# A change to a kernel

A Trainium2 kernel in raw Bass. Each change is traced through the code before it is run; then its result is given, and at the end why.

## The inputs

From the reference program:

~~~python
kernel_name = 'mk_macaron_d2_jaxref_r8_4f1001'
~~~

The reference program's inputs, by name, type and shape:

~~~text
L0_attn_hidden_states: float32 [4, 1024, 256]
L0_attn_Wq: float32 [2048, 256]
L0_attn_bq: float32 [2048]
L0_attn_Wk: float32 [512, 256]
L0_attn_bk: float32 [512]
L0_attn_Wv: float32 [512, 256]
L0_attn_bv: float32 [512]
L0_attn_Wo: float32 [256, 2048]
L0_ffn_weight: float32 [256, 256]
L0_ffn_bias: float32 [256]
L1_attn_w_qkv: float32 [256, 6144]
L1_attn_w_out: float32 [2048, 256]
L1_ffn_Wr: float32 [256, 1]
L1_ffn_br: float32 [1]
L1_ffn_W1: float32 [256, 1024]
L1_ffn_b1: float32 [1024]
L1_ffn_W2: float32 [1024, 256]
L1_ffn_b2: float32 [256]
~~~

## The kernel

This version passes the check below. Parts that the changes do not touch are left out, as marked.

~~~python
import concourse.bass as bass
from concourse import mybir
from contextlib import ExitStack
F32 = mybir.dt.float32
F32R = mybir.dt.float32r
BF16 = mybir.dt.bfloat16
ALU = mybir.AluOpType
ACT = mybir.ActivationFunctionType
AX = mybir.AxisListType
P = 128
B, S, D = 4, 1024, 256
KT = D // P
TB = S // P
NT = B * TB
H, HD = 16, 128
KVH = 4
GQ = H // KVH
CH = 512
NC = S // CH
TC = CH // P
# ... lines 21 to 28 left out
def split3(nc, out, ah, al, bh, bl, start, stop):
    nc.tensor.matmul(out, al, bh, start=start, stop=False)
    nc.tensor.matmul(out, ah, bh, start=False, stop=False)
    return nc.tensor.matmul(out, ah, bl, start=False, stop=stop)
FIRST, MID, LAST, TAIL, AHEAD = "first", "mid", "last", "tail", "ahead"
class Shared:
    def __init__(self, nc, ctx):
        def sb(name, shape, dt):
            return ctx.enter_context(nc.sbuf_tensor(name, shape, dt))
        self.x = sb("x_resident", [P, NT, D], F32)
        self.ident = sb("ident", [P, P], F32)
# ... lines 40 to 52 left out
    def sem(self, name):
        self.sems.append(self.nc.alloc_semaphore(name=name))
        return self.sems[-1]
# ... lines 56 to 59 left out
def aggregate(nc, dve, sh, s_mv, g, n=TB, lo=0):
    hi = lo + n
    mean_e, m2_e, mean_o, m2_o = (sh.stats[:, lo:hi, i] for i in (1, 2, 4, 5))
    nc.vector.tensor_tensor(sh.agg[:, 0, lo:hi], mean_e, mean_o, ALU.subtract).then_inc(s_mv, 1)
# ... lines 64 to 74 left out
class Ln:
    def __init__(self, sh, tag):
        self.stats, self.mv, self.eps, self.rstd = (sh.sem(f"{tag}_{n}") for n in ("stats", "mv", "eps", "rstd"))
def ln_rstd(nc, pool, sh, ln, g, n=TB, lo=0):
    at = slice(lo, lo + n)
# ... lines 80 to 83 left out
SC = float(HD) ** -0.5
# ... lines 85 to 87 left out
ROUTED_JOBS = {10: ("R", 0), 11: ("R", 1), 30: ("G", 0), 31: ("T", 0), 32: ("T", 1), 33: ("M1", 0), 34: ("M1", 1),
               35: ("M1", 2), 36: ("M1", 3), 37: ("HX", 0), 39: ("HX", 1), 41: ("M2", 0), 43: ("M2", 1), 45: ("M2", 2),
               47: ("M2", 3), 50: ("SC", 0), 51: ("SC", 1), 52: ("SC", 2), 53: ("SC", 3)}
QUANT_JOBS = {10: ("QT", 0), 12: ("QT", 1), 13: ("QP", 0), 14: ("QP", 1), 15: ("QP", 2), 16: ("QP", 3)}
TURN_JOBS = {5: ("X", 0), 6: ("X", 1), 7: ("X", 2), 8: ("X", 3)}
# ... lines 93 to 99 stand in the diff
class Plan:
    def __init__(self, begin, end, rows, chain, tail, banks, own):
        self.rows, self.banks = rows, banks
        self.at, self.first, self.last = {}, {}, {}
        t = begin
        for kind, b, earliest in chain:
            t = max(t, earliest)
            jobs, count = STEPS[kind]
            for s in range(count):
                while s in jobs and len(rows(t)) > 1:
# ... lines 110 to 113 left out
        for kind, b in tail:
# ... lines 115 to 117 left out
        self.begin, self.end = begin, t + 1
# ... lines 119 to 124 left out
        self.place, self.claim, self.high, self.by_dve, self.by_act, self.taker = {}, {}, {}, {}, {}, []
# ... lines 126 to 134 left out
        self.at[t] = kind, b, s
        self.first.setdefault((kind, b), t)
        self.last[kind, b] = t
# ... lines 138 to 140 left out
        kind, b, s = self.at[t]
# ... lines 142 to 148 left out
        self.claim[key] = len(self.taker)
        if kind in HIGHS:
# ... lines 151 to 154 left out
    def made(self, kind, v, part):
        return self.place[kind, v, part] + 1
class Chain:
# ... lines 158 to 176 left out
        self.before = sb("before", [P, P], F32)
# ... lines 178 to 189 left out
        self.zero, self.one = self.cols[:, 0:1], self.cols[:, 1:2]
# ... lines 191 to 203 left out
    def begin(self, sh, tag, plan, ps_job, tile):
        def sem(name):
            return sh.sem(f"{tag}_{name}")
        self.plan, self.ps_job, self.tile, self.own_emptied = plan, ps_job, tile, {}
        self.ln = Ln(sh, tag)
        self.made, self.high, self.taken, self.took = (sem(n) for n in ("made", "high", "taken", "took"))
        self.xs_set, self.w_hi, self.w_lo = sem("xs"), sem("w_hi"), sem("w_lo")
        self.q_xn, self.q_amax, self.q_sc, self.q_rec, self.q_qm, self.q_qb, self.q_bias, self.q_add = (
            sem(f"q_{n}") for n in ("xn", "amax", "scale", "rec", "qm", "qb", "bias", "add"))
        self.f_xn, self.f_dot, self.f_l, self.f_half, self.f_add, self.f_nm, self.f_e, self.f_cmp = (
            sem(f"f_{n}") for n in ("xn", "dot", "l", "half", "add", "nm", "e", "cmp"))
        self.f_part, self.f_rank, self.f_hot, self.f_sel, self.f_es, self.f_zs, self.f_zi, self.f_wt = (
            sem(f"f_{n}") for n in ("part", "rank", "hot", "sel", "es", "zs", "zi", "wt"))
        self.f_g, self.f_gh, self.f_gl, self.f_oh = (sem(f"f_{n}") for n in ("g", "gh", "gl", "oh"))
        self.f_ol = sem("f_ol")
# ... lines 219 to 229 left out
def wait_emptied(pe, c, n):
    if n >= c.plan.banks:
        by, count = c.plan.taker[n - c.plan.banks]
        pe.wait_ge({"act": c.took, "dve": c.taken, **c.own_emptied}[by], count)
def claim(pe, c, kind, v, part):
    wait_emptied(pe, c, c.plan.claim[kind, v, part])
# ... lines 236 to 246 left out
        kind, b, s = c.plan.at[t]
        for part, steps in ((W1, W1_STEPS), (W2, W2_STEPS)):
# ... lines 249 to 257 left out
def split_mlp(nc, pool, c, part, v, src):
    hi, lo = weight_unit(c, part, v)
    f, m = v // 8, v % 8 // 2
    if part == W1:
        pool.wait_ge(c.made, c.plan.made("G", f, 0) if m < 2 else c.plan.made("M1", f, m - 2))
    else:
        pool.wait_ge(c.made, c.plan.made("HX", f, 1) if m == 0 else c.plan.made("M2", f, m - 1))
    n = mlp_split(part, v)
    nc.gpsimd.tensor_tensor(hi, src, c.zero.to_broadcast([P, D]), ALU.add).then_inc(c.w_hi, 1)
    pool.wait_ge(c.w_hi, n)
    nc.gpsimd.tensor_tensor(lo, src, hi.bitcast(F32), ALU.subtract).then_inc(c.w_lo, 1)
# ... lines 269 to 280 left out
def pool_background(nc, pool, sh, c, t):
    if t not in c.plan.at:
        return
    kind, b, s = c.plan.at[t]
# ... lines 285 to 287 left out
    if kind in QUANT:
        if s == 6:
            pool.wait_ge(c.q_xn, TB * (n + 1))
            at = c.group(b, 0, TB)
            nc.gpsimd.tensor_tensor(at, at, sh.bias_half[:].unsqueeze(1).to_broadcast([P, TB, D]), ALU.add).then_inc(c.q_bias, 1)
        if 14 <= s < 18:
            j = s - 14
            pool.wait_ge(c.q_bias, n + 1)
            pool.wait_ge(c.taken, c.plan.by_dve["QP", n, j])
            at = c.group(b, 2 * j, 2 * j + 2)
            nc.gpsimd.tensor_tensor(at, at, c.half, ALU.add).then_inc(c.q_add, 1)
    if kind in ROUTED and s in HALVES:
        i = HALVES.index(s)
        pool.wait_ge(c.f_half, 4 * n + i + 1)
        at = c.group(b, 2 * i, 2 * i + 2)
        nc.gpsimd.tensor_tensor(at, c.half, at, ALU.add).then_inc(c.f_add, 1)
def act_evict(nc, act, c, t):
    if not c.plan.job(t - 1):
        return
    kind, v, part = c.plan.job(t - 1)
    if kind in ("QP", "M2", "SC"):
        return
    act.wait_ge(c.made, c.plan.made(kind, v, part))
    src = c.bank(kind, v, part)
    if kind == "QT":
        nc.scalar.activation(c.qT[:, 4 * part:4 * part + 4].rearrange("p t k d -> p (t k d)"), src[:].bitcast(BF16),
                             ACT.Copy).then_inc(c.took, 1)
    elif kind == "X":
        nc.scalar.activation(c.xh[:, v % 2, :, PAIR // 2 * part:PAIR // 2 * (part + 1)],
                             src[:].rearrange("p (k t) -> p k t", k=KT), ACT.Copy).then_inc(c.high, 1)
    elif kind == "R":
        nc.scalar.activation(c.row[:, part * CH:(part + 1) * CH], src[:], ACT.Copy).then_inc(c.took, 1)
    elif kind == "G":
        act.wait_ge(c.f_add, 4 * v + 4)
        nc.scalar.activation(c.fh, src[:, 0:D].rearrange("p (k t) -> p k t", k=KT), ACT.Copy).then_inc(c.high, 1)
    elif kind == "T":
        nc.scalar.activation(c.hotT[:, 4 * part:4 * part + 4, :].rearrange("p t d -> p (t d)"), src[:],
                             ACT.Copy).then_inc(c.took, 1)
    elif kind == "M1":
        nc.scalar.activation(c.hid[:, part * D:(part + 1) * D], src[:, 0:D], ACT.Copy).then_inc(c.took, 1)
# ... lines 328 to 340 left out
    kind, b, s = c.plan.at[t]
    n = c.plan.no[kind, b]
    if kind in QUANT:
# ... lines 344 to 353 left out
    if kind in ROUTED:
# ... lines 355 to 369 left out
    kind, v, part = c.plan.job(t - 1)
    b = c.plan.at[t - 1][1]
    if kind in ACT_TAKES:
        return
    src = c.bank(kind, v, part)
    if kind in ("X", "G"):
# ... lines 376 to 424 left out
def dve_compare(nc, dve, c, n, q):
    j, what = divmod(q, 3)
    own = c.logit[:, j:j + 1]
# ... lines 428 to 437 left out
def dve_background(nc, dve, sh, c, t):
    if t not in c.plan.at:
        return
    kind, b, s = c.plan.at[t]
# ... lines 442 to 452 left out
    if kind in QUANT:
# ... lines 454 to 466 left out
    if kind in ROUTED:
# ... lines 468 to 498 left out
        if s in (38, 40):
            i = (s - 38) // 2
            dve.wait_ge(c.f_gh, 2 * n + i + 1)
            nc.vector.tensor_tensor(c.gl[:, 4 * i:4 * i + 4, :], c.g, c.gh[:, 4 * i:4 * i + 4, :].bitcast(F32),
                                    ALU.subtract).then_inc(c.f_gl, 1)
        if s == 49:
            dve.wait_ge(c.f_oh, n + 1)
            nc.vector.tensor_tensor(c.ofl, c.o[:], c.ofh.bitcast(F32), ALU.subtract).then_inc(c.f_ol, 1)
def pe_background(nc, pe, sh, c, t):
    if not c.plan.job(t):
        return
    kind, v, part = c.plan.job(t)
# ... lines 511 to 541 left out
        last = nc.tensor.matmul(out[:, D:D + TB], c.one.to_broadcast([P, P]), c.ex[:], start=True, stop=True)
# ... lines 543 to 545 left out
    elif kind == "M1":
        pe.wait_ge(c.w_lo, mlp_split(W1, 8 * v + 2 * part + 1))
        if part == 0:
            pe.wait_ge(c.taken, c.plan.by_dve["G", v, 0])
# ... lines 550 to 570 left out
    last.then_inc(c.made, 1)
class KvWeights:
    def __init__(self, nc, sh, ctx):
        def sb(name, shape, dt):
            return ctx.enter_context(nc.sbuf_tensor(f"li_{name}", shape, dt))
        self.hi, self.lo = (sb(f"wkv_{part}", [P, KT, 2 * KVH * HD], F32R) for part in ("hi", "lo"))
        self.bias = sb("bkv", [P, 2 * KVH * HD], F32)
def first_layer_phase(nc, sh, c, kv, a):
    with ExitStack() as ctx:
        def sb(name, shape, dt):
            return ctx.enter_context(nc.sbuf_tensor(f"qa_{name}", shape, dt))
        def sem(name):
            return sh.sem(f"qa_{name}")
# ... lines 584 to 601 left out
        s_w, s_id, s_v, s_wt, s_const, s_small, s_kv, s_kvh, s_kvl = (
            sem(n) for n in ("w", "ident", "w_chain", "w_turned", "const", "small", "kv", "kv_hi", "kv_lo"))
        s_st, s_mv, s_eps, s_rstd, s_xn, s_amax, s_sc, s_rec, s_qm, s_qb, s_t, s_qT, s_acc, s_y, s_yb, s_x = (sem(n) for n in (
            "stats", "mv", "eps", "rstd", "xn", "amax", "scale", "rec", "qm", "qb", "t", "qT", "acc", "y", "ybias", "x"))
        sh.x_in = [sem(f"x_in{b}") for b in range(B)]
# ... lines 607 to 611 left out
        def _(sp):
# ... lines 613 to 618 left out
            sp.dma_start(kv.bias[:], a["lin_kv_b"].partition_broadcast(P)).then_inc(s_small, 16)
# ... lines 620 to 627 left out
        def _(pool):
            nc.gpsimd.memset(sh.ident[:], 0.0).then_inc(s_id, 1)
# ... lines 630 to 642 left out
            for i in range(TB // 2):
                x = sh.x[:, 2 * i:2 * i + 2, :]
                nc.gpsimd.tensor_tensor(x, x, sh.bias_half[:].unsqueeze(1).to_broadcast([P, 2, D]), ALU.add).then_inc(s_yb, 1)
# ... lines 646 to 651 left out
        def _(dve):
# ... lines 653 to 676 left out
            for h in range(2):
# ... lines 678 to 681 left out
                nc.vector.tensor_reduce(amax[:, at], xn[:, at, :], AX.X, ALU.max, apply_absolute_value=True).then_inc(s_amax, 1)
# ... lines 683 to 686 left out
            dve.wait_ge(s_kvh, 1)
            nc.vector.tensor_tensor(wl, w_raw, wh.bitcast(F32), ALU.subtract).then_inc(s_kvl, 1)
# ... lines 689 to 697 left out
        def _(act):
            act.wait_ge(s_kv, 16)
            nc.scalar.activation(wh, w_raw, ACT.Copy).then_inc(s_kvh, 1)
            for j in range(TB + 1):
                if j < TB:
                    if j % 4 == 0:
                        act.wait_ge(s_rec, j // 4 + 1)
                    nc.scalar.activation(qm[:, j, :], xn[:, j, :], ACT.Copy, scale=rec[:, j:j + 1], bias=MAGIC).then_inc(s_qm, 1)
                if j >= 1:
                    act.wait_ge(s_qm, j)
                    nc.scalar.activation(qb[:, j - 1, :], qm[:, j - 1, :], ACT.Copy, bias=-MAGIC).then_inc(s_qb, 1)
# ... lines 709 to 732 left out
                                            start=(k == 0), stop=(k == KT - 1))
                if j % 2:
                    last.then_inc(s_acc, 1)
LAG = 2
LOOP = 2 * H
# ... lines 738 to 762 stand in the diff
    m = t - LAG
    if 0 <= m < LOOP * B:
        for j in range(3):
# ... lines 766 to 775 stand in the diff
        for kind, v, part in rows.get(t, []):
            if kind == "KV":
                kv_time[t] = len(kv_time), v, part
    made_time = {}
    for t in range(BEGIN, END + LAG):
        for kind, v, part in rows.get(t, []):
            if kind == "MADE":
                made_time[t] = 2 * v + part
    with ExitStack() as ctx:
        def sb(name, shape, dt):
            return ctx.enter_context(nc.sbuf_tensor(f"li_{name}", shape, dt))
        def pair(name, shape):
            return sb(f"{name}_hi", shape, F32R), sb(f"{name}_lo", shape, F32R)
        def sem(name):
            return sh.sem(f"li_{name}")
        xh, xl = c.xh, c.xl
        xs = sb("xn", [P, 2, PAIR], F32)
        wh, wl, bkv = kv.hi, kv.lo, kv.bias
        z = sb("z", [P, 3, 2 * PK], F32)
# ... lines 795 to 801 stand in the diff
        wo_raw = sb("wo_raw", [P, CH], F32)
        woh, wol = pair("wo", [P, CH])
        wq_raw = sb("wq_raw", [P, 2, KT * HD], F32)
        wqh, wql = pair("wq", [P, 2, KT * HD])
        wq_kept = nc.dram_tensor("li_wq_kept", (H, 2, P, KT * HD), F32).ap()
        wo_kept = nc.dram_tensor("li_wo_kept", (2 * KVH, 2, P, CH), F32).ap()
        bias_in = sb("bias_in", [P, H], F32)
        bias = sb("bias", [P, 2, H], F32)
        norm = sb("norm", [P, TC], F32)
        rnorm = sb("rnorm", [P, TC], F32)
# ... lines 812 to 822 stand in the diff
        s_wq_kept, s_wq_back = ([sem(f"{n}{i}") for i in range(2)] for n in ("wq_kept", "wq_back"))
        s_wo_kept, s_wo_back = sem("wo_kept"), sem("wo_back")
        s_q, s_uq, s_eq, s_f, s_ph, s_pl, s_y, s_norm, s_rn, s_x, s_y3, s_x3 = (sem(n) for n in (
            "q", "uq", "eq", "f", "ph", "pl", "y", "norm", "rn", "x", "y3", "x3"))
        s_raw = [sem("raw0"), sem("raw1")]
        s_split = sem("split")
# ... lines 829 to 836 stand in the diff
        def q_step(t):
            return 0 <= t < END
        def y_step(t):
            return LAG <= t < END + LAG
        def x_tile_of(m, j):
            return sh.x[:, m // LOOP * TB + m % 2 * TC + j, :]
        def ready(dve, kind, b):
            if kind == "QA":
                dve.wait_ge(sh.x_in[b], 16)
            if kind == "QB":
# ... lines 847 to 855 stand in the diff
                if hh >= 2:
                    sp.wait_ge(s_wql, hh - 1)
                sp.dma_start(wq_raw[:, hh % 2, :], a["lin_q_w"][hh, :, :]).then_inc(s_wq[hh % 2], 16)
            def keep_wq(hh):
                sp.wait_ge(s_wql, hh + 1)
                sp.dma_start(wq_kept[hh, 0], wqh[:, hh % 2, :].bitcast(F32)).then_inc(s_wq_kept[hh % 2], 16)
                sp.dma_start(wq_kept[hh, 1], wql[:, hh % 2, :].bitcast(F32)).then_inc(s_wq_kept[hh % 2], 16)
            def fetch_wq(hh):
                if hh == H:
                    sp.wait_ge(s_wq_kept[0], 32 * (H // 2))
                    sp.wait_ge(s_wq_kept[1], 32 * (H // 2))
                sp.wait_ge(s_q, 2 * hh - 2)
                sp.dma_start(wqh[:, hh % 2, :].bitcast(F32), wq_kept[hh % H, 0]).then_inc(s_wq_back[hh % 2], 16)
                sp.dma_start(wql[:, hh % 2, :].bitcast(F32), wq_kept[hh % H, 1]).then_inc(s_wq_back[hh % 2], 16)
# ... lines 870 to 878 left out
            def fetch_wo(i):
                if i == 2 * KVH:
                    sp.wait_ge(s_wo_kept, 32 * 2 * KVH)
                sp.wait_ge(c.made, made("MADE", (i - 1) // 2, (i - 1) % 2))
                sp.dma_start(woh[:].bitcast(F32), wo_kept[i % (2 * KVH), 0]).then_inc(s_wo_back, 16)
                sp.dma_start(wol[:].bitcast(F32), wo_kept[i % (2 * KVH), 1]).then_inc(s_wo_back, 16)
# ... lines 885 to 910 left out
        def _(pool):
            n = 0
            def split_wq(hh):
# ... lines 914 to 921 left out
                nc.gpsimd.tensor_tensor(wql[:, par, :], wq_raw[:, par, :], wqh[:, par, :].bitcast(F32),
                                        ALU.subtract).then_inc(s_wql, 1)
            pool.wait_ge(s_bias_in, 16)
            nc.gpsimd.tensor_tensor(bias[:, 0, :], c.zero.to_broadcast([P, H]), bias_in[:], ALU.subtract).then_inc(s_bias, 1)
            nc.gpsimd.tensor_tensor(bias[:, 1, :], bias_in[:], c.one.to_broadcast([P, H]), ALU.add).then_inc(s_bias, 1)
            split_wq(0)
            for t in range(BEGIN, plan.end):
                if q_step(t - 1):
                    k = t - 1
                    pool.wait_ge(s_ph, k + 1)
                    nc.gpsimd.tensor_tensor(pl[:, k % (LAG + 1), :], f[:, k % 2, :], ph[:, k % (LAG + 1), :].bitcast(F32),
                                            ALU.subtract).then_inc(s_pl, 1)
                if y_step(t - 1):
                    m = t - 1 - LAG
                    pool.wait_ge(s_y3, m + 1)
                    x = x_tile_of(m, 3)
                    nc.gpsimd.tensor_tensor(x, ybuf[:, m % 2, :], x, ALU.add).then_inc(s_x3, 1)
# ... lines 939 to 945 stand in the diff
                if made_time.get(t + 1, 2 * KVH) < 2 * KVH:
                    i = made_time[t + 1]
                    pool.wait_ge(s_woh, i + 1)
                    nc.gpsimd.tensor_tensor(wol[:], wo_raw[:], woh[:].bitcast(F32), ALU.subtract).then_inc(s_wol, 1)
                for part, v in mlp_pieces(c, t):
                    pool.wait_ge(s_raw[n % 2], 16 * (n // 2) + 16)
                    split_mlp(nc, pool, c, part, v, raw[:, n % 2, :])
                    nc.gpsimd.sem_inc(s_split, 1)
                    n += 1
                if t + 3 in NORM_FIRST:
                    ln_rstd(nc, pool, sh, ln, NORM_FIRST.index(t + 3), TB, TB)
                pool_background(nc, pool, sh, c, t)
        @block.scalar
        def _(act):
            def evict(t):
                for kind, v, part in rows.get(t - 1, []):
                    if kind == "KV":
                        continue
                    act.wait_ge(c.made, made(kind, v, part))
                    src = c.bank(kind, v, part)
# ... lines 966 to 991 stand in the diff
                    if t >= 2:
                        act.wait_ge(s_pl, t - 1)
                    nc.scalar.activation(f[:, t % 2, :], c.own_bank(("QUERY", t)), ACT.Relu, scale=-1.0,
                                         bias=bias[:, 0, t // 2 % H:t // 2 % H + 1]).then_inc(s_uq, 1)
                    act.wait_ge(s_uq, t + 1)
                    nc.scalar.activation(f[:, t % 2, :], f[:, t % 2, :], ACT.Exp, scale=-1.0).then_inc(s_eq, 1)
                if y_step(t):
                    act.wait_ge(s_y, t - LAG + 1)
                    if t > LAG:
                        act.wait_ge(s_rn, t - LAG)
                    for own, banks in out_banks(t - LAG):
                        last = nc.scalar.activation(norm[:, own], ps[:, banks, D], ACT.Copy, bias=ATT_EPS)
                    last.then_inc(s_norm, 1)
                if t - 1 in kv_time:
                    k, v, i = kv_time[t - 1]
                    act.wait_ge(c.taken, by_dve["KV", v, i])
                    nc.scalar.activation(ekk[:, k % 2, :], z[:, k % 3, 0:PK], ACT.Relu, scale=-1.0).then_inc(s_ek, 1)
                    act.wait_ge(s_ek, 2 * k + 1)
                    nc.scalar.activation(ekk[:, k % 2, :], ekk[:, k % 2, :], ACT.Exp, scale=-1.0).then_inc(s_ek, 1)
# ... lines 1011 to 1019 stand in the diff
                    act.wait_ge(s_rn, m + 1)
                    if m >= 2:
                        act.wait_ge(s_x3, m - 1)
                    nc.scalar.activation(ybuf[:, m % 2, :], c.own_bank(("OUT", m, 3))[:, 0:D], ACT.Copy, scale=rnorm[:, 3:4]).then_inc(s_y3, 1)
                if made_time.get(t + 1, 2 * KVH) < 2 * KVH:
                    i = made_time[t + 1]
                    act.wait_ge(s_wo, 16 * i + 16)
                    if i:
                        act.wait_ge(s_wo_kept, 32 * i)
                        act.wait_ge(c.made, made("MADE", (i - 1) // 2, (i - 1) % 2))
                    nc.scalar.activation(woh[:], wo_raw[:], ACT.Copy).then_inc(s_woh, 1)
        @block.vector
        def _(dve):
            def evict(t):
                for kind, v, part in rows.get(t - 1, []):
                    src = c.bank(kind, v, part)
                    if kind == "KV":
                        k = kv_time[t - 1][0]
                        dve.wait_ge(c.made, made(kind, v, part))
                        if k >= 3:
                            dve.wait_ge(s_kl, k - 2)
                        at = v % 2 * 2 * PK
                        nc.vector.tensor_tensor(z[:, k % 3, :], src[:], bkv[:, at:at + 2 * PK], ALU.add).then_inc(c.taken, 1)
                        continue
                    dve.wait_ge(c.high, high[kind, v, part])
                    if kind == "N":
# ... lines 1046 to 1058 stand in the diff
                                                ALU.subtract).then_inc(c.taken, 1)
            def normalise(t):
                for b, first in enumerate(NORM_FIRST):
                    s = t - first + 5
                    if 0 <= s < 3:
                        if s == 0 and b >= 1:
                            dve.wait_ge(c.q_add, 4 * plan.no["QA", b] + 4)
# ... lines 1066 to 1070 left out
                if t + 1 in NORM_AT:
# ... lines 1072 to 1074 left out
                    if part >= 2:
                        dve.wait_ge(c.made, made("N", b, part - 2))
                    elif b:
                        dve.wait_ge(c.made, made("N", b - 1, part + 2))
                    for j in range(2):
                        layernorm_tile(nc, sh, xs[:, part % 2, j * D:(j + 1) * D], sh.x[:, b * TB + 2 * part + j, :],
                                       TB + 2 * part + j).then_inc(s_xs, 1)
# ... lines 1082 to 1087 stand in the diff
                    zk = z[:, k % 3, 0:PK]
                    nc.vector.scalar_tensor_tensor(zk, zk, 1.0, ekk[:, k % 2, :], ALU.add, ALU.max).then_inc(s_phik, 1)
                normalise(t)
                dve_background(nc, dve, sh, c, t)
                if q_step(t):
                    dve.wait_ge(s_eq, t + 1)
                    nc.vector.scalar_tensor_tensor(f[:, t % 2, :], c.own_bank(("QUERY", t)), bias[:, 1, t // 2 % H:t // 2 % H + 1], f[:, t % 2, :],
                                                   ALU.add, ALU.max).then_inc(s_f, 1)
                if y_step(t):
                    m = t - LAG
# ... lines 1098 to 1103 left out
                    for j in range(3):
                        x = x_tile_of(m, j)
                        nc.vector.scalar_tensor_tensor(x, c.own_bank(("OUT", m, j))[:, 0:D], rnorm[:, j:j + 1], x, ALU.mult, ALU.add).then_inc(s_x, 1)
        @block.tensor
        def _(pe):
            def job(kind, v, part):
                out = claim(pe, c, kind, v, part)
                if kind == "N":
                    pe.wait_ge(s_xs, TB * v + 2 * part + 2)
                    for j in range(2):
                        for k in range(KT):
                            last = nc.tensor.transpose(out[:, k * 2 * P + j * P:k * 2 * P + (j + 1) * P],
                                                       xs[:, part % 2, j * D + k * P:j * D + (k + 1) * P], sh.ident[:])
                elif kind == "KV":
                    b, p = divmod(v, 2)
                    if p == 0 and part % 2 == 0:
                        pe.wait_ge(c.taken, by_dve["N", b, part // 2])
                    ts, ws = slice(part * P, (part + 1) * P), slice(p * 2 * PK, (p + 1) * 2 * PK)
# ... lines 1122 to 1138 stand in the diff
                    else:
# ... lines 1140 to 1146 stand in the diff
                        pe.wait_ge(s_wql, t // 2 + 1)
                    elif t % 2 == 0:
                        pe.wait_ge(s_wq_back[t // 2 % 2], 32 * (t // 2 // 2 - H // 2 + 1))
                    wait_emptied(pe, c, plan.claim["QUERY", t])
                    ts = slice((t % 2) * CH, (t % 2 + 1) * CH)
                    for k in range(KT):
                        ws = slice(k * HD, (k + 1) * HD)
                        last = split3(nc, c.own_bank(("QUERY", t)), wqh[:, t // 2 % 2, ws], wql[:, t // 2 % 2, ws],
                                      xh[:, t // LOOP % 2, k, ts], xl[:, t // LOOP % 2, k, ts], start=(k == 0), stop=(k == KT - 1))
                    last.then_inc(s_q, 1)
                if y_step(t):
                    m = t - LAG
                    head = m // 2 % H
                    pe.wait_ge(s_pl, m + 1)
                    if m % 4 == 0:
                        pe.wait_ge(c.taken, by_dve["MADE", m // LOOP * KVH + head // GQ, head // 2 % 2])
                    for j in range(TC):
                        wait_emptied(pe, c, plan.claim["OUT", m, j])
                        ts = slice(j * P, (j + 1) * P)
# ... lines 1166 to 1171 stand in the diff
UNITS = B * H
RING = 4
SLOTS = TB * UNITS
XS = 3
def head_jobs(u):
    own, nxt, last = 0 <= u < UNITS, u + 1 < UNITS, u >= 1
    if u < 0:
        return [(0, "K", 0, 0, False), (1, "K", 0, 1, False), (4, "V", 0, 0, False), (5, "Q", 0, 0, False),
                (6, "V", 0, 1, False), (7, "Q", 0, 1, False)]
    rows = []
    if nxt:
        rows += [(0, "K", u + 1, 0, False), (1, "K", u + 1, 1, False)]
    if u % 2 == 0 and own and u:
        rows += [(1, "V", u // 2, 1, True)]
    if last:
        rows += [(2, "Y", u - 1, 0, False), (3, "Y", u - 1, 1, False)]
# ... lines 1188 to 1202 left out
def attention_rows(heads, t):
    rows = []
# ... lines 1205 to 1218 left out
def attention_phase(nc, sh, c, a, out):
    WK, WQ, WV, WO = range(4)
    heads = {u: head_jobs(u) for u in range(-1, UNITS + 1)}
    plan = Plan(0, SLOTS + TB, lambda t: attention_rows(heads, t),
                [("QB", 1, 4), ("FA", 1, 0), ("X", 1, 0), ("QB", 2, 0), ("FA", 2, 0), ("X", 2, 0), ("FB", 0, TB * H + TB),
                 ("QB", 3, 0), ("FA", 3, 0), ("X", 3, 0), ("FB", 1, 2 * TB * H + TB), ("FB", 2, 3 * TB * H + TB)], [], 3, turns_at)
    made, high, by_dve, by_act = plan.made, plan.high, plan.by_dve, plan.by_act
    w_in = a["attn_w"]
    with ExitStack() as ctx:
        def sb(name, shape, dt):
            return ctx.enter_context(nc.sbuf_tensor(f"at_{name}", shape, dt))
        def pair(name, shape):
            return sb(f"{name}_hi", shape, F32R), sb(f"{name}_lo", shape, F32R)
        def sem(name):
            return sh.sem(f"at_{name}")
# ... lines 1234 to 1248 left out
        ps_job = [ctx.enter_context(nc.psum_tensor(f"at_ps_job{i}", [P, CH], F32)) for i in range(3)]
        s_spill, s_back = sem("spill"), sem("back")
        s_raw = [sem(f"raw{i}") for i in range(RING)]
        s_wh, s_split = [sem(f"wh{i}") for i in range(4)], sem("split")
        s_w = [sem(f"w{i}") for i in range(4)]
        s_score, s_max, s_exp, s_rinv = (sem(n) for n in ("score", "max", "exp", "rinv"))
        s_pT, s_ph, s_pl = (sem(n) for n in ("pT", "ph", "pl"))
        s_o, s_oh, s_ol = (sem(n) for n in ("o", "oh", "ol"))
        s_out = sem("out")
# ... lines 1258 to 1262 left out
        (f_w, f_whi, f_xn, f_dot, f_l, f_half, f_x, f_row, f_cmp, f_prank, f_rank, f_hot, f_peak, f_e, f_sel, f_es) = (sem(f"last_{n}") for n in (
            "w", "w_hi", "xn", "dot", "l", "half", "x", "row", "cmp", "prank", "rank", "hot", "peak", "e", "sel", "es"))
        (f_tA, f_hotT, f_got, f_fh, f_fl, f_z, f_zs, f_zi, f_wt, f_hid, f_hide, f_hx, f_g, f_gh, f_gl, f_m2, f_o, f_oh, f_ol, f_sc,
         f_out) = (sem(f"last_{n}") for n in (
# ... lines 1267 to 1285 left out
        def ready(dve, kind, b):
            if kind == "QB" and b == 3:
                dve.wait_ge(s_back, 16)
            if kind == "FB":
                dve.wait_ge(c.taken, by_dve["Y", b * H + H - 1, 3])
# ... lines 1291 to 1321 left out
        def _(sp):
# ... lines 1323 to 1327 left out
            for t in range(plan.begin, plan.end):
# ... lines 1329 to 1333 left out
                for b in range(B - 1):
                    if t == plan.last["FB", b]:
                        sp.wait_ge(c.taken, by_dve["SC", plan.no["FB", b], 3])
# ... lines 1337 to 1344 left out
            sp.wait_ge(s_out, 16 * (B - 1 + TB // 2))
        @block.gpsimd
        def _(pool):
            nil = c.zero.to_broadcast([P, D])
            nil3 = c.zero.unsqueeze(1).to_broadcast([P, KT, HD])
            n = 0
            def split(part, v):
                src, none = raw[:, n % RING, :], nil
                pool.wait_ge(s_raw[n % RING], 16 * (n // RING) + 16)
                if part in (W1, W2):
                    split_mlp(nc, pool, c, part, v, src)
                    nc.gpsimd.sem_inc(s_split, 1)
                    return
                if part in (LAST_W1, LAST_W2):
# ... lines 1359 to 1370 left out
                    nc.gpsimd.tensor_tensor(lo, src, hi.bitcast(F32), ALU.subtract).then_inc(f_w, 1)
                    pool.wait_ge(f_w, k)
                    nc.gpsimd.sem_inc(s_split, 1)
                    return
                if part == WV:
                    hi, lo = (w[:, :, (v % 2) * HD:(v % 2 + 1) * HD] for w in (wvh, wvl))
                    src, none = src.rearrange("p (k d) -> p k d", k=KT), nil3
                    if v >= 2:
                        pool.wait_ge(c.made, made("V", v // 2 - 1, 3))
                else:
                    at = min(part, 2)
                    hi, lo = wh[:, at, :], wl[:, at, :]
                    if v >= 1:
                        kind, last = {WK: ("K", 1), WQ: ("Q", 1), WO: ("Y", 3)}[part]
                        pool.wait_ge(c.made, made(kind, v - 1, last))
                nc.gpsimd.tensor_tensor(hi, src, none, ALU.add).then_inc(s_wh[part], 1)
                pool.wait_ge(s_wh[part], v + 1)
                nc.gpsimd.tensor_tensor(lo, src, hi.bitcast(F32), ALU.subtract).then_inc(s_w[part], 1)
                pool.wait_ge(s_w[part], v + 1)
                nc.gpsimd.sem_inc(s_split, 1)
# ... lines 1391 to 1480 left out
        def _(dve):
# ... lines 1482 to 1536 left out
            def last_compare(j, n):
                own = c.logit[:, j:j + 1]
# ... lines 1539 to 1778 left out
def build(nc, a, out):
    with ExitStack() as ctx:
        sh = Shared(nc, ctx)
        c = Chain(nc, sh, lambda name, shape, dt: ctx.enter_context(nc.sbuf_tensor(f"ch_{name}", shape, dt)))
        with ExitStack() as linear:
            kv = KvWeights(nc, sh, linear)
# ... lines 1785 to 1824 left out
~~~

## The check

Each version is built for the chip and then run in the instruction-level simulator with its race detector on. The run must end, and the outputs must be finite and agree with the reference within bounds. A version can fail by a data race, a semaphore race, a deadlock, NaN or inf, wrong values, a read of memory that it has not written, or a refusal by the build. The simulator fills memory that was never written with NaN and refuses most reads of bytes that still belong to an earlier tile. The race detector takes semaphore waits and drains, with what follows from them, as order. Queue order serves between TensorE's matmuls and transposes, except in the row-tile case below; on another engine it does not order a compute instruction's write after an earlier compute instruction's read, whatever the distance. It also counts as data races, when nothing orders them, two engines on one PSUM bank and 32-partition quadrant, reads included; two matmuls from different row tiles of one tiling mode into one bank and quadrant; and two Pool instructions in which different Q7 cores both read or both write the same 16 partitions, the cores being counted from each operand's start partition. A wait on an engine's compute instruction covers its earlier compute instructions. Most reads of SBUF or PSUM bytes last written under another tensor's name are refused, padding included.

## Change 1, to the kernel above

~~~diff
--- before.py
+++ after.py
@@ -93,7 +93,7 @@
 STEPS = {"QA": (QUANT_JOBS, 18), "QB": (QUANT_JOBS, 18), "FA": (ROUTED_JOBS, 55), "FB": (ROUTED_JOBS, 55), "X": (TURN_JOBS, 10)}
 QUANT, ROUTED = ("QA", "QB"), ("FA", "FB")
 ACT_TAKES = ("QT", "R", "T", "M1", "HX")
-HIGHS = ("K", "Q", "V", "X", "G", "N", "SUM", "TURN", "MADE")
+HIGHS = ("K", "Q", "V", "X", "G", "N", "TURN", "MADE")
 W1, W2 = "W1", "W2"
 LAST_W1, LAST_W2 = "LAST_W1", "LAST_W2"
 W1_STEPS, W2_STEPS = (31, 32, 34, 35), (40, 42, 44, 46)
@@ -738,25 +738,31 @@
 MW = D + 2
 KW = 2 * CH // 4
 PK = 2 * HD
-KROW = 2 * PK + 2
-NORM_FIRST = [-17] + [LOOP * (b - 1) + 11 for b in range(1, B)]
+CHUNK = HD + 2
+KROW = 4 * CHUNK
+KVR = 6
+BANKS = 7
+NORM_FIRST = [-17, 11] + [LOOP * (b - 1) + 1 for b in range(2, B)]
 NORM_AT = {first + 2 * part: (b, part) for b, first in enumerate(NORM_FIRST) for part in range(4)}
+def kv_steps(v):
+    b, p = divmod(v, 2)
+    if p == 0 and b < 2:
+        return [(LOOP - H - 1 if b else -H) + i for i in range(TB)]
+    return [LOOP * b + H * p - 23 + 2 * i for i in range(TB)]
 def linear_rows():
-    rows = {}
-    for b in range(B):
-        for p in range(2):
-            t = LOOP * b - H * (1 - p)
-            for i in range(TB):
-                rows.setdefault(t + i, []).append(("KV", 2 * b + p, i))
-            for j in range(2):
-                g = KVH * b + 2 * p + j
-                rows.setdefault(t + 11 + j, []).append(("SUM", g, 0))
-                rows.setdefault(t + 13 + j, []).append(("TURN", g, 0))
-                for i in range(2):
-                    rows.setdefault(t + 15 + 4 * j + 2 * i, []).append(("MADE", g, i))
+    rows, sums = {}, {}
+    for v in range(2 * B):
+        steps = kv_steps(v)
+        for i, t in enumerate(steps):
+            rows.setdefault(t, []).append(("KV", v, i))
+            sums[t + 5] = v, i
+        done = steps[-1] + 5
+        rows.setdefault(done + 2, []).append(("TURN", v, 0))
+        for i in range(4):
+            rows.setdefault(done + 4 + 2 * i, []).append(("MADE", 2 * v + i // 2, i % 2))
     for t, (b, part) in NORM_AT.items():
         rows.setdefault(t, []).append(("N", b, part))
-    return rows
+    return rows, sums
 def step_claims(t):
     if 0 <= t < LOOP * B:
         yield ("QUERY", t), "phi", t + 1
@@ -766,10 +772,10 @@
             yield ("OUT", m, j), "x", 3 * m + j + 1
         yield ("OUT", m, 3), "y3", m + 1
 def linear_attention_phase(nc, sh, c, kv, a):
-    rows = linear_rows()
+    rows, sums = linear_rows()
     BEGIN, END = NORM_FIRST[0] - 6, LOOP * B
     plan = Plan(BEGIN, END + LAG + 2, lambda t: rows.get(t, []),
-                [("QA", 1, -18), ("QA", 2, 0), ("QA", 3, 0), ("QB", 0, LOOP + LAG + 2), ("FA", 0, 0), ("X", 0, 3 * LOOP + 1)], [], 8, step_claims)
+                [("QA", 1, -18), ("QA", 2, 0), ("QA", 3, 0), ("QB", 0, LOOP + LAG + 2), ("FA", 0, 0), ("X", 0, 3 * LOOP + 1)], [], BANKS, step_claims)
     made, high, by_dve = plan.made, plan.high, plan.by_dve
     kv_time = {}
     for t in range(BEGIN, END):
@@ -795,7 +801,8 @@
         ekk = sb("ekk", [P, 2, PK], F32)
         f = sb("f", [P, 2, CH], F32)
         ph, pl = pair("phi", [P, LAG + 1, CH])
-        kvh, kvl = pair("kv", [P, TB, KROW])
+        nil = sb("nil", [P, P], F32R)
+        kvh, kvl = pair("kv", [P, KVR, KROW])
         kvs = sb("kvs", [P, 2, HD], F32)
         kvTh, kvTl = pair("kvT", [P, 2, HD])
         mh, ml = pair("m", [P, H, MW])
@@ -812,11 +819,12 @@
         ybuf = sb("ybuf", [P, 2, D], F32)
         raw = sb("raw", [P, 2, D], F32)
         ps = ctx.enter_context(nc.psum_tensor("li_ps", [P, 8, CH], F32))
-        c.begin(sh, "lc", plan, [ps[:, i, :] for i in range(8)], lambda b: TB * b)
+        c.begin(sh, "lc", plan, [ps[:, i, :] for i in range(BANKS)], lambda b: TB * b)
         c.first_x = 0
         ln = Ln(sh, "li")
         s_ones = sem("ones")
         s_xs, s_ek, s_phik, s_kvh, s_kl, s_kvs = (sem(n) for n in ("xs", "ek", "phik", "kvh", "kl", "kvs"))
+        s_tile, s_sum, s_den, s_sum_out = (sem(n) for n in ("tile", "sum", "den", "sum_out"))
         s_wo, s_woh, s_wol = (sem(n) for n in ("wo", "woh", "wol"))
         s_wq = [sem("wq0"), sem("wq1")]
         s_wqh, s_wql, s_bias_in, s_bias = (sem(n) for n in ("wqh", "wql", "bias_in", "bias"))
@@ -829,8 +837,8 @@
         c.own_emptied = {"phi": s_f, "x": s_x, "y3": s_y3}
         block = ctx.enter_context(nc.Block())
         def out_banks(m):
-            at = plan.claim["OUT", m, 0] % 8
-            n = min(TC, 8 - at)
+            at = plan.claim["OUT", m, 0] % BANKS
+            n = min(TC, BANKS - at)
             yield slice(0, n), slice(at, at + n)
             if n < TC:
                 yield slice(n, TC), slice(0, TC - n)
@@ -847,9 +855,13 @@
                 dve.wait_ge(s_x, 3 * LOOP)
                 dve.wait_ge(s_x3, LOOP)
         c.ready = ready
-        def old_sums(eng, v):
-            if v:
-                eng.wait_ge(c.made, made("SUM", 2 * v - 1, 0))
+        chunks = lambda kvx, k: kvx[:, k % KVR, :].rearrange("p (c w) -> p c w", c=4)
+        acc = ps[:, BANKS, :]
+        acc_window = [slice(2 * CHUNK, 2 * CHUNK + D), slice(KROW - D, KROW)]
+        acc_kv = [acc[:, 0:HD], acc[:, 2 * D - CHUNK:2 * D - 2]]
+        acc_den = [acc[:, HD:CHUNK], acc[:, 2 * D - 2:2 * D]]
+        def sums_end(t):
+            return sums[t][0] if t in sums and sums[t][1] == TB - 1 else None
         @block.sync
         def _(sp):
             def load_wq(hh):
@@ -939,7 +951,8 @@
                 if t - 3 in kv_time:
                     k, v, i = kv_time[t - 3]
                     pool.wait_ge(s_kvh, k + 1)
-                    nc.gpsimd.tensor_tensor(kvl[:, i, 0:2 * PK], z[:, k % 3, :], kvh[:, i, 0:2 * PK].bitcast(F32),
+                    nc.gpsimd.tensor_tensor(chunks(kvl, k)[:, :, 0:HD], z[:, k % 3, :].rearrange("p (c d) -> p c d", c=4),
+                                            chunks(kvh, k)[:, :, 0:HD].bitcast(F32),
                                             ALU.subtract).then_inc(s_kl, 1)
                 if t % 2 == 0 and 0 <= t < 2 * H - 2:
                     split_wq(t // 2 + 1)
@@ -966,26 +979,31 @@
                     if kind == "N":
                         nc.scalar.activation(xh[:, v % 2, :, 2 * P * part:2 * P * (part + 1)],
                                              src[:].rearrange("p (k t) -> p k t", k=KT), ACT.Copy).then_inc(c.high, 1)
-                    elif kind == "SUM":
-                        g = v % KVH
-                        nc.scalar.activation(kvs[:, g % 2, :], src[:, (g % 2) * HD:(g % 2 + 1) * HD], ACT.Copy).then_inc(s_kvs, 1)
-                        nc.scalar.activation(mh[:, GQ * g:GQ * (g + 1), D:MW], src[:, PK:PK + 2].unsqueeze(1).to_broadcast([P, GQ, 2]),
-                                             ACT.Copy).then_inc(c.high, 1)
                     elif kind == "TURN":
-                        nc.scalar.activation(kvTh[:, v % 2, :], src[:, 0:HD], ACT.Copy).then_inc(c.high, 1)
+                        nc.scalar.activation(kvTh[:].rearrange("p j d -> p (j d)"), src[:, 0:2 * HD], ACT.Copy).then_inc(c.high, 1)
                     else:
                         at = GQ * (v % KVH) + 2 * part
                         nc.scalar.activation(mh[:, at:at + 2, 0:D], src[:].rearrange("p (a d) -> p a d", a=2),
                                              ACT.Copy).then_inc(c.high, 1)
-            for t in range(TB):
-                nc.scalar.activation(kvh[:, t, 2 * PK:KROW], c.one.to_broadcast([P, 2]), ACT.Copy).then_inc(s_ones, 1)
-                nc.scalar.activation(kvl[:, t, 2 * PK:KROW], c.zero.to_broadcast([P, 2]), ACT.Copy).then_inc(s_ones, 1)
+            nc.scalar.activation(nil[:], c.zero.to_broadcast([P, P]), ACT.Copy).then_inc(s_ones, 1)
+            for k in range(KVR):
+                for j in (2, 3):
+                    nc.scalar.activation(chunks(kvh, k)[:, j, HD:CHUNK], c.one.to_broadcast([P, 2]), ACT.Copy).then_inc(s_ones, 1)
+                    nc.scalar.activation(chunks(kvl, k)[:, j, HD:CHUNK], c.zero.to_broadcast([P, 2]), ACT.Copy).then_inc(s_ones, 1)
             for t in range(BEGIN, plan.end):
                 if q_step(t - 1):
                     act.wait_ge(s_f, t)
                     nc.scalar.activation(ph[:, (t - 1) % (LAG + 1), :], f[:, (t - 1) % 2, :], ACT.Copy).then_inc(s_ph, 1)
                 evict(t)
                 act_evict(nc, act, c, t)
+                if sums_end(t - 1) is not None:
+                    v = sums_end(t - 1)
+                    act.wait_ge(s_sum, v + 1)
+                    for j in range(2):
+                        g = 2 * (v % 2) + j
+                        nc.scalar.activation(kvs[:, j, :], acc_kv[j], ACT.Copy).then_inc(s_kvs, 1)
+                        nc.scalar.activation(mh[:, GQ * g:GQ * (g + 1), D:MW], acc_den[j].unsqueeze(1).to_broadcast([P, GQ, 2]),
+                                             ACT.Copy).then_inc(s_den, 1)
                 if q_step(t):
                     act.wait_ge(s_q, t + 1)
                     act.wait_ge(s_bias, 2)
@@ -1011,9 +1029,10 @@
                 if t - 2 in kv_time:
                     k, v, i = kv_time[t - 2]
                     act.wait_ge(s_phik, k + 1)
-                    if i == 0:
-                        old_sums(act, v)
-                    nc.scalar.activation(kvh[:, i, 0:2 * PK], z[:, k % 3, :], ACT.Copy).then_inc(s_kvh, 1)
+                    if k >= KVR:
+                        act.wait_ge(s_tile, k - KVR + 1)
+                    nc.scalar.activation(chunks(kvh, k)[:, :, 0:HD], z[:, k % 3, :].rearrange("p (c d) -> p c d", c=4),
+                                         ACT.Copy).then_inc(s_kvh, 1)
                 act_background(nc, act, c, t)
                 if y_step(t):
                     m = t - LAG
@@ -1046,13 +1065,9 @@
                         at = (slice(None), v % 2, slice(None), slice(2 * P * part, 2 * P * (part + 1)))
                         nc.vector.tensor_tensor(xl[at], src[:].rearrange("p (k t) -> p k t", k=KT), xh[at].bitcast(F32),
                                                 ALU.subtract).then_inc(c.taken, 1)
-                    elif kind == "SUM":
-                        at = (slice(None), slice(GQ * (v % KVH), GQ * (v % KVH + 1)), slice(D, MW))
-                        nc.vector.tensor_tensor(ml[at], src[:, PK:PK + 2].unsqueeze(1).to_broadcast([P, GQ, 2]),
-                                                mh[at].bitcast(F32), ALU.subtract).then_inc(c.taken, 1)
                     elif kind == "TURN":
-                        nc.vector.tensor_tensor(kvTl[:, v % 2, :], src[:, 0:HD], kvTh[:, v % 2, :].bitcast(F32),
-                                                ALU.subtract).then_inc(c.taken, 1)
+                        nc.vector.tensor_tensor(kvTl[:].rearrange("p j d -> p (j d)"), src[:, 0:2 * HD],
+                                                kvTh[:].rearrange("p j d -> p (j d)").bitcast(F32), ALU.subtract).then_inc(c.taken, 1)
                     else:
                         at = (slice(None), slice(GQ * (v % KVH) + 2 * part, GQ * (v % KVH) + 2 * part + 2), slice(0, D))
                         nc.vector.tensor_tensor(ml[at], src[:].rearrange("p (a d) -> p a d", a=2), mh[at].bitcast(F32),
@@ -1082,6 +1097,14 @@
             for t in range(BEGIN, plan.end):
                 evict(t)
                 dve_evict(nc, dve, sh, c, t)
+                if sums_end(t - 1) is not None:
+                    v = sums_end(t - 1)
+                    for j in range(2):
+                        g = 2 * (v % 2) + j
+                        dve.wait_ge(s_den, 2 * v + j + 1)
+                        at = (slice(None), slice(GQ * g, GQ * (g + 1)), slice(D, MW))
+                        nc.vector.tensor_tensor(ml[at], acc_den[j].unsqueeze(1).to_broadcast([P, GQ, 2]), mh[at].bitcast(F32),
+                                                ALU.subtract).then_inc(s_sum_out, 1)
                 if t - 2 in kv_time:
                     k = kv_time[t - 2][0]
                     dve.wait_ge(s_ek, 2 * k + 2)
@@ -1122,17 +1145,12 @@
                     for k in range(KT):
                         last = split3(nc, out[:], xh[:, b % 2, k, ts], xl[:, b % 2, k, ts], wh[:, k, ws], wl[:, k, ws],
                                       start=(k == 0), stop=(k == KT - 1))
-                elif kind == "SUM":
-                    pe.wait_ge(s_kl, TB * (v // 2 + 1))
-                    ds = slice((v % 2) * HD, (v % 2 + 1) * HD)
-                    for t in range(TB):
-                        last = split3(nc, out[:, 0:PK + 2], kvh[:, t, ds], kvl[:, t, ds], kvh[:, t, PK:], kvl[:, t, PK:],
-                                      start=(t == 0), stop=(t == TB - 1))
                 elif kind == "TURN":
-                    pe.wait_ge(s_kvs, v + 1)
-                    last = nc.tensor.transpose(out[:, 0:HD], kvs[:, v % 2, :], sh.ident[:])
+                    pe.wait_ge(s_kvs, 2 * v + 2)
+                    for j in range(2):
+                        last = nc.tensor.transpose(out[:, j * HD:(j + 1) * HD], kvs[:, j, :], sh.ident[:])
                 else:
-                    pe.wait_ge(c.taken, by_dve["TURN", v, 0])
+                    pe.wait_ge(c.taken, by_dve["TURN", v // 2, 0])
                     i = 2 * v + part
                     if i < 2 * KVH:
                         pe.wait_ge(s_wol, i + 1)
@@ -1140,7 +1158,21 @@
                         pe.wait_ge(s_wo_back, 32 * (i - 2 * KVH + 1))
                     last = split3(nc, out[:], kvTh[:, v % 2, :], kvTl[:, v % 2, :], woh[:], wol[:], start=True, stop=True)
                 last.then_inc(c.made, 1)
-            pe.wait_ge(s_ones, 2 * TB)
+            def add_sums(v, i):
+                k = TB * v + i
+                pe.wait_ge(s_kl, k + 1)
+                if i == 0:
+                    pe.wait_ge(s_sum_out, 2 * v)
+                    nc.tensor.matmul(acc, nil[:], nil[:].unsqueeze(1).to_broadcast([P, 4, P]), start=True, stop=False)
+                for j in range(2):
+                    own = slice(j * CHUNK, j * CHUNK + HD)
+                    last = split3(nc, acc[:, j * D:(j + 1) * D], kvh[:, k % KVR, own], kvl[:, k % KVR, own],
+                                  kvh[:, k % KVR, acc_window[j]], kvl[:, k % KVR, acc_window[j]],
+                                  start=False, stop=(i == TB - 1 and j == 1))
+                last.then_inc(s_tile, 1)
+                if i == TB - 1:
+                    nc.tensor.sem_inc(s_sum, 1)
+            pe.wait_ge(s_ones, 4 * KVR + 1)
             for t in range(BEGIN, plan.end):
                 if q_step(t):
                     if t % 2 == 0 and t // 2 < H:
@@ -1166,6 +1198,8 @@
                         last = split3(nc, c.own_bank(("OUT", m, j))[:, 0:MW], ph[:, m % (LAG + 1), ts], pl[:, m % (LAG + 1), ts],
                                       mh[:, head, :], ml[:, head, :], start=True, stop=True)
                     last.then_inc(s_y, 1)
+                if t in sums:
+                    add_sums(*sums[t])
                 for kind, v, part in rows.get(t, []):
                     job(kind, v, part)
                 pe_background(nc, pe, sh, c, t)
~~~

### Trace

1. Hunks in order.
   - `HIGHS` loses "SUM".
   - `KROW` becomes 520 through `CHUNK` = 130. `KVR` = 6 and `BANKS` = 7 are new. Norm and KV steps move, and `linear_rows` also returns `sums`.
   - `Plan` gets 7 banks.
   - `nil` is added, and `kvh/kvl` shrink to 6 slots of 520.
   - `c.begin` gets banks 0..6. Semaphores `s_tile, s_sum, s_den, s_sum_out` are added.
   - `out_banks` wraps at 7.
   - `old_sums` goes. `acc` = bank 7, with windows and slices, is added.
   - Pool and ACT write `kvl/kvh` in chunks. ACT evicts the sums from `acc` and fills the ones.
   - DVE evicts the denominators from `acc`. TURN handles two heads.
   - PE drops the SUM job, gains `add_sums`, and waits for 4 * KVR + 1 on `s_ones`.

2. Column arithmetic. A slot holds K0, K1, V0, V1 at 0, 130, 260, 390.
   - Window 0 is 260:516 into `acc[:, 0:256]`. V0 lands at 0:128 and its ones at 128:130, which match `acc_kv[0]` and `acc_den[0]`.
   - Window 1 is 264:520 into 256:512. V1 starts at 256 + 126 = 382, matching `2 * D - CHUNK` = 382, and the ones land at 510:512.
   - Padding after chunks 0 and 1 is never read, since `own` covers 0:128 and 130:258. Chunks 2 and 3 get their ones before use: 1 + 6 * 4 = 25 increments, which is the wait.

3. Accumulation. At i = 0 the `nil` matmul with `start=True` writes all 512 columns as zero. The Trainium skill's PSUM page states that a first matmul clears bits over the whole bank and sets those it writes. The later `start=False` matmuls therefore add in both halves. No other group lives in bank 7, because `c.begin` lists only 0..6.

4. Schedule of KV and sums. For v = 0, KV runs at -16..-9 and the sums at -11..-4. For v = 1, KV is at -7..7 by twos and the sums end at 12. For v = 2 it is 15..22, ending at 27. For v = 7 it is 89..103, ending at 108. Steps never cross, so `kv_time` numbers k = 8v + i, which agrees with `add_sums`.

5. Can the ring of 6 stall or be overwritten? ACT writes tile k at KV + 2 after `act.wait_ge(s_tile, k - KVR + 1)`. At one tile per step, tile k - 6 was summed at KV - 1. For k = 6 the wait is 1, given by tile 0 at -11, and the write is at -8. Pool follows `s_kvh`, and so inherits the order. PE waits `s_kl` k + 1, and Pool gives it at KV + 3, before the sum at KV + 5. Neither stall nor overwrite.

6. Removed waits. `old_sums` guarded the reuse of `kvh`, and the `s_tile` wait now does that. The `by_dve["TURN", v // 2, 0]` wait matches one TURN per v. `kvs` is rewritten only after ACT's earlier wait on the previous TURN's `made`. `kvTh` is rewritten after the next TURN's `made`, which follows the earlier MADE matmuls on PE.

7. `mh` denominators. For v = 2, ACT writes groups 0 and 1 at step 28. Batch 0 used those heads for m = 0..15, up to step 17. Those PE reads precede the sums. For v = 1 the write is at 13, and head 8 is first used at 18. DVE's `ml` write precedes the MADE eviction that PE waits for.

8. Norm timing. N for b = 1 is at 11, 13, 15, 17, and KV parts 0, 2, 4, 6 at 15, 17, 19, 21 wait for it. For b = 2, N starts at 33, after the last batch 0 query at 31.

9. Is `s_sum` a completion signal? PE issues `last.then_inc(s_tile, 1)` and then a bare `nc.tensor.sem_inc(s_sum, 1)` with no wait between. The skill's PSUM page says a sequencer-only increment can fire while the matmul is in flight. The Pool code does wait first: `pool.wait_ge(s_w[part], v + 1)` before `nc.gpsimd.sem_inc(s_split, 1)`. For v = 0, ACT at step -3 has no printed wait on a later PE instruction: `rows` has nothing at -4. The background job there is QA step 14, a QP, for which `act_evict` returns before its wait. So `act.wait_ge(s_sum, v + 1)` alone stands between the last matmuls and ACT's read of bank 7. How the detector treats this bare increment is not printed, but by the skill's account the order is missing.

10. Who touches bank 7 during eviction? ACT's order for v = 0 is:
    - read `acc_kv[0]`
    - read `acc_den[0]`, `s_den` = 1
    - read `acc_kv[1]`
    - read `acc_den[1]`, `s_den` = 2

    DVE at j = 0 runs `dve.wait_ge(s_den, 2 * v + j + 1)`, a wait for 1, and then reads `acc_den[0]`.

    Does anything keep ACT's j = 1 reads away from that DVE read? ACT has no wait inside its loop: `s_sum_out` is waited for only by PE. DVE does not wait for 2 until its own j = 1. DVE's first read and ACT's `acc_kv[1]` read are therefore unordered, on the same bank and all four quadrants. Different columns do not help: the skill's PSUM page says ACT and DVE reads of one bank and quadrant collide, disjoint columns included. The same happens for v = 7 (waits 15 and 16).

11. The reset side. PE waits `s_sum_out` at 2v, so both DVE reads of v - 1 are done. DVE's wait for `s_den` 2v covers ACT's earlier reads too. That edge is closed.

12. Space. Each of `kvh/kvl` goes from 8 * 514 * 4 = 16448 bytes to 6 * 520 * 4 = 12480, and `nil` adds 512, so the total falls. All `acc` operands are used by PE, ACT and DVE only, as PSUM allows.

13. Weighing. Arithmetic, ring, schedule and reuse hold. The PSUM bank conflict between ACT's second pair of reads and DVE's first read is unordered for every v, starting at step -3. The bare PE increment in step 9 is a second possible race on the same bank, a moment earlier. Both fall in the same class, so the race detector is expected to report a data race on bank 7.

Verdict before the run: it fails with a data race (chance of passing: 4 in 100).

### Result

The version failed with a data race.

~~~text
PsumBankConflict: PSUM bank conflict (core 0): Activation READ(li_ps) and the earlier PE WRITE(li_ps) both use PSUM bank 7, partitions 0-31, and nothing orders them: the earlier instruction is PE instruction #183 and engine Activation is only synchronized with PE instructions through #173.
Prior Instruction I-6641 :  PE Matmult out=[dt.float32@li_ps_set+3840:[[4096, 128], [1, 256]]] in=[dt.float32r@li_kv_lo_set+784:[[3120, 128], [1, 256]], dt.float32r@li_kv_hi_set+650:[[3120, 128], [1, 128]]] start_tensor_calc=False stop_tensor_calc=True tile_size=(128, 128) tile_position=(0, 0)  update:S[li_tile]++1
Current Instruction I-1737 : ACT Activation wait:S[li_sum]>=1 out=[dt.float32@li_kvs_set:[[256, 128], [1, 128]]] in=[dt.float32@li_ps_set+3584:[[4096, 128], [1, 128]], 0, 1, 0] func=ActivationFunctionType.Copy  update:S[li_kvs]++1
~~~

## Trying a fix

Step 9 found it: ACT I-1737 waits for `li_sum`, raised by the bare `sem_inc`; PE #183, I-6641, raises `li_tile` itself. ACT should wait for that completion, `TB * (v + 1)`. Step 10's ACT/DVE overlap on bank 7 needs DVE to wait for both `s_den` increments.

~~~diff
--- before.py
+++ after.py
@@ -825,5 +825,5 @@
         s_ones = sem("ones")
         s_xs, s_ek, s_phik, s_kvh, s_kl, s_kvs = (sem(n) for n in ("xs", "ek", "phik", "kvh", "kl", "kvs"))
-        s_tile, s_sum, s_den, s_sum_out = (sem(n) for n in ("tile", "sum", "den", "sum_out"))
+        s_tile, s_den, s_sum_out = (sem(n) for n in ("tile", "den", "sum_out"))
         s_wo, s_woh, s_wol = (sem(n) for n in ("wo", "woh", "wol"))
         s_wq = [sem("wq0"), sem("wq1")]
@@ -999,5 +999,5 @@
                 if sums_end(t - 1) is not None:
                     v = sums_end(t - 1)
-                    act.wait_ge(s_sum, v + 1)
+                    act.wait_ge(s_tile, TB * (v + 1))
                     for j in range(2):
                         g = 2 * (v % 2) + j
@@ -1102,5 +1102,5 @@
                     for j in range(2):
                         g = 2 * (v % 2) + j
-                        dve.wait_ge(s_den, 2 * v + j + 1)
+                        dve.wait_ge(s_den, 2 * v + 2)
                         at = (slice(None), slice(GQ * g, GQ * (g + 1)), slice(D, MW))
                         nc.vector.tensor_tensor(ml[at], acc_den[j].unsqueeze(1).to_broadcast([P, GQ, 2]), mh[at].bitcast(F32),
@@ -1171,6 +1171,4 @@
                                   start=False, stop=(i == TB - 1 and j == 1))
                 last.then_inc(s_tile, 1)
-                if i == TB - 1:
-                    nc.tensor.sem_inc(s_sum, 1)
             pe.wait_ge(s_ones, 4 * KVR + 1)
             for t in range(BEGIN, plan.end):
~~~

The eighth, sixteenth and later multiples of `s_tile` come from the last matmul of each `v`, so ACT reads finished sums. DVE then starts after all four ACT reads, and PE resets bank 7 after both DVE reads. ACT needs no DVE step in between, so no wait cycle arises, and the next tile's increment follows the counted ones on PE. The remaining risk is a hidden fault in the moved schedule or in left-out lines. Chance of passing: 82 in 100.

The patched version passed the check.

The run confirms that the patched version passes; it was not run on a chip. The patch cures the fault by putting ACT's wait on the last matmul's own increment. The longer DVE wait gives up the overlap of DVE's first read with ACT's j = 1 reads, which the bank rule forbids anyway. The two changed waits were run together, so neither is proven alone. The seven job banks, the ring and the moved schedule all stay.

## Why change 1 failed

The PSUM page of the Trainium skill gives the rule: semaphore operations run on the sequencer, which waits only for dispatch of earlier instructions, so a bare increment after a matmul is not a completion signal.

Before the change, the SUM job ended in `last.then_inc(c.made, 1)`, on the matmul itself. ACT waited for `c.made`, and DVE waited for `c.high`, which ACT's last read of the bank raised. The change replaced both of these waits.

A run on the chip could be harmed, since the bare increment can fire while the matmul is in flight. By the PSUM page, a TensorE write and a ScalarE read that meet on one bank and quadrant raise an error and mostly return wrong data; an early read can also take partial sums.

The trace in hindsight. The forecast was right. Step 9 decided it: it finds no later PE wait on ACT at step -3 and places the unordered pair on bank 7, which the message confirms. Step 13 calls it "a second possible race" behind the ACT and DVE reads, yet it is the one reported; step 13 itself places it "a moment earlier". Step 9's doubt about how the detector treats a bare increment is settled: it gives no order. Step 10's conflict follows from the code (waits 1 and 2 for v = 0, 15 and 16 for v = 7), but no run shows it, and the patched version no longer has it.

To carry over. When a new PSUM accumulation is handed to another engine, check that the awaited increment is one that follows completion: on the last matmul, on a later compute instruction of the same engine, or on a drain. A bare `sem_inc` serves only where the engine has first drained, or has waited for an increment that covers the matmul. Where two engines then read the same quadrant of that bank, check that the second waits for all of the first's reads there, whatever the columns.
